# A change to a kernel

A Trainium2 kernel in raw Bass. Each change is traced through the code before it is run; then its result is given, and at the end why.

## The inputs

From the reference program:

~~~python
kernel_name = 'mk_gnn_ffn_d4_gnn_r32_06ce2b'
~~~

The reference program's inputs, by name, type and shape:

~~~text
x: float32 [3125, 256]
src: int32 [50000]
dst: int32 [50000]
edge_attr_50: float32 [50000, 50]
edge_type_8: int32 [50000]
edge_weight: float32 [50000]
node_vec: float32 [3125]
L0_gnn_weight: float32 [8, 8192]
L0_ffn_gate_w: float32 [256, 16]
L0_ffn_gate_b: float32 [16]
L0_ffn_w1: float32 [16, 256, 512]
L0_ffn_b1: float32 [16, 512]
L0_ffn_w2: float32 [16, 512, 256]
L0_ffn_b2: float32 [16, 256]
L0_ffn_gamma: float32 [256]
L0_ffn_beta: float32 [256]
L1_gnn_gat_w: float32 [256, 256]
L1_gnn_gat_a_src: float32 [4, 64]
L1_gnn_gat_a_tgt: float32 [4, 64]
L1_gnn_gat_b: float32 [256]
L1_gnn_ln_local_g: float32 [256]
L1_gnn_ln_local_b: float32 [256]
L1_gnn_ln_global_g: float32 [256]
L1_gnn_ln_global_b: float32 [256]
L1_gnn_ln2_g: float32 [256]
L1_gnn_ln2_b: float32 [256]
L1_gnn_in_proj_w: float32 [512, 256]
L1_gnn_conv_w: float32 [256, 4]
L1_gnn_conv_b: float32 [256]
L1_gnn_x_proj_w: float32 [48, 256]
L1_gnn_dt_proj_w: float32 [256, 16]
L1_gnn_dt_proj_b: float32 [256]
L1_gnn_A_log: float32 [256, 16]
L1_gnn_D_param: float32 [256]
L1_gnn_out_proj_w: float32 [256, 256]
L1_gnn_wl: float32 [256, 256]
L1_gnn_wg: float32 [256, 256]
L1_gnn_ff1_w: float32 [512, 256]
L1_gnn_ff1_b: float32 [512]
L1_gnn_ff2_w: float32 [256, 512]
L1_gnn_ff2_b: float32 [256]
L1_ffn_W_gat: float32 [256, 16]
L1_ffn_att_src: float32 [4, 4]
L1_ffn_att_dst: float32 [4, 4]
L1_ffn_b_gat: float32 [16]
L1_ffn_ln_gamma: float32 [16]
L1_ffn_ln_beta: float32 [16]
L1_ffn_W1: float32 [4, 256, 512]
L1_ffn_b1: float32 [4, 512]
L1_ffn_W2: float32 [4, 512, 256]
L1_ffn_b2: float32 [4, 256]
L1_ffn_edge_index: int32 [2, 32768]
L2_gnn_W: float32 [8, 256, 32]
L2_gnn_a: float32 [8, 64]
L2_ffn_gate_w: float32 [256, 8]
L2_ffn_gate_b: float32 [8]
L2_ffn_w1: float32 [8, 256, 1024]
L2_ffn_b1: float32 [8, 1024]
L2_ffn_w2: float32 [8, 1024, 256]
L2_ffn_b2: float32 [8, 256]
L3_gnn_mlp_w1: float32 [50, 256]
L3_gnn_mlp_b1: float32 [256]
L3_gnn_mlp_w2: float32 [256, 256]
L3_gnn_mlp_b2: float32 [256]
L3_gnn_lin1_w: float32 [256, 256]
L3_gnn_lin2_w: float32 [256, 256]
L3_gnn_lin2_b: float32 [256]
L3_gnn_lin_w: float32 [256, 256]
L3_gnn_lin_b: float32 [256]
L3_ffn_router_w1: float32 [256, 128]
L3_ffn_router_b1: float32 [128]
L3_ffn_router_w2: float32 [128, 6]
L3_ffn_router_b2: float32 [6]
L3_ffn_expert_w1: float32 [6, 256, 256]
L3_ffn_expert_b1: float32 [6, 256]
L3_ffn_expert_w2: float32 [6, 256, 256]
L3_ffn_expert_b2: float32 [6, 256]
L3_ffn_expert_w3: float32 [6, 256, 256]
L3_ffn_expert_b3: float32 [6, 256]
~~~

## The kernel

This version passes the check below. Parts that the changes do not touch are left out, as marked.

~~~python
import math
from contextlib import ExitStack
import numpy as np
import concourse.bass as bass
from concourse import mybir
ALU = mybir.AluOpType
ACT = mybir.ActivationFunctionType
AX_X = mybir.AxisListType.X
F32 = mybir.dt.float32
I32 = mybir.dt.int32
BF16 = mybir.dt.bfloat16
RMAX = bass.bass_isa.ReduceOp.max
ds = bass.ds
N, D, E = 3125, 256, 50000
P = 125
NT = N // P
G = 4
# ... lines 18 to 47 left out
    def ps(self, name, shape, dt=F32):
        self.k.uid += 1
        return self.ctx.enter_context(self.nc.psum_tensor(f"{name}_{self.k.uid}", shape, dt))
# ... lines 51 to 76 left out
def load_all(k, a, x_rows, edge, edge_w, small, ramp_r):
    nc = k.nc
    with stage(k) as s:
        made, loaded = s.sem("made"), s.sem("loaded")
        with s.block() as block:
# ... lines 82 to 91 left out
            def _(pool):
                nc.gpsimd.memset(k.ones[:], 1.0).then_inc(made, 1)
                nc.gpsimd.memset(k.ident[:], 0.0).then_inc(made, 1)
                pool.wait_ge(made, 2)
                nc.gpsimd.affine_select(out=k.ident[:], in_=k.ident[:], compare_op=ALU.not_equal, fill=1.0, base=0,
                                        pattern=[[-1, 128]], channel_multiplier=1).then_inc(made, 1)
                for ramp, base, pattern, by in ((k.ramp_p, 0, [[0, 1]], 1), (k.ramp_p1, 1, [[0, 1]], 1), (k.ramp_t, 0, [[1, NT]], 0), (k.ramp_r1, 1, [[1, P]], 0), (ramp_r, 0, [[1, P]], 0)):
# ... lines 99 to 107 left out
        tri, before, ones = s.sb("tri", [128, 128], BF16), s.sb("before", [KC, 4, EC], BF16), s.sb("ones_b", [128, 128], BF16)
# ... lines 109 to 117 left out
        ps, ps_pos, ps_s = s.ps("ps", [P, 4, 512]), s.ps("ps_pos", [128, 2, 512]), s.ps("ps_s", [128, 512])
# ... lines 119 to 274 left out
def normalise_all(k, rows, cols, eps=EPS):
    nc = k.nc
    with stage(k) as s:
# ... lines 278 to 281 left out
        ps = s.ps("turned", [128, 4, 512])
        chain, var, sd, rows_done, turned, copied = (s.sem(n) for n in ("chain", "var", "sd", "rows_done", "turned", "copied"))
        with s.block() as block:
# ... lines 285 to 308 left out
            def _(pe):
                for t in range(NT):
# ... lines 311 to 313 left out
                    nc.tensor.transpose(ps[:, t % 4, 0:P], rows[:, t, 0:128], k.ident[0:P, 0:P])
                    nc.tensor.transpose(ps[:, t % 4, P:2 * P], rows[:, t, 128:256], k.ident[0:P, 0:P]).then_inc(turned, 1)
# ... lines 316 to 318 left out
    R = 3
# ... lines 320 to 369 left out
            @block.scalar
            def _(act):
                nc.scalar.preload_act_table_set("natural_log_exp_and_others")
                act.wait_ge(w_in, 64)
                for g in range(NGR):
                    b = g % 2
                    if g >= 2:
                        act.wait_ge(hs_done, g - 1)
                    for c in range(2):
                        act.wait_ge(hid_mm, 2 * g + c + 1)
                        nc.scalar.activation(pos[:, b, c, :], ps_h[:, b, c, :], ACT.Relu, bias=b1[:, c:c + 1])
                        ins = nc.scalar.activation(hid[:, b, c, :], ps_h[:, b, c, :], ACT.Abs, bias=b1[:, c:c + 1])
                    ins.then_inc(hid_act, 1)
                    act.wait_ge(hid_act, g + 1)
                    nc.scalar.activation(hid[:, b, :, :], hid[:, b, :, :], ACT.Exp, scale=-1.0).then_inc(hid_exp, 1)
                    act.wait_ge(hid_exp, g + 1)
                    nc.scalar.activation(hid[:, b, :, :], hid[:, b, :, :], ACT.Ln, bias=1.0).then_inc(hid_ln, 1)
            @block.vector
            def _(dve):
                dve.wait_ge(w_in, 64)
                def shifted(g):
                    dve.wait_ge(hid_ln, g + 1)
                    if g >= 2:
                        dve.wait_ge(fil_mm, 2 * (g - 1))
                    nc.vector.scalar_tensor_tensor(hs[:, g % 2, :, :], hid[:, g % 2, :, :], -math.log(2.0), pos[:, g % 2, :, :], ALU.add, ALU.add).then_inc(hs_done, 1)
                shifted(0)
                for g in range(NGR):
                    if g + 1 < NGR:
                        shifted(g + 1)
                    if g >= R:
                        dve.wait_ge(sent[g % R], 16 * G * (g // R))
                    nc.vector.tensor_copy(rec[:, g % R, :, D:RW], fld[:, g * G:(g + 1) * G, :])
                    for h in range(2):
                        dve.wait_ge(fil_mm, 2 * g + h + 1)
                        nc.vector.tensor_tensor(rec[:, g % R, 2 * h:2 * h + 2, 0:D], ps_f[:, g % 2, 2 * h:2 * h + 2, :],
                                                b2[:].unsqueeze(1).to_broadcast([128, 2, D]), ALU.add).then_inc(rec_done, 1)
            @block.gpsimd
            def _(pool):
                for c in range(EC):
                    g, j = c // G, c % G
                    pool.wait_ge(rec_done, 2 * g + j // 2 + 1)
                    rows = min(128, E - c * 128)
                    nc.gpsimd.indirect_dma_start(k.rec, bass.IndirectOffsetOnAxis(slot_i[0:rows, c:c + 1], 0), rec[0:rows, g % R, j, :], None).then_inc(sent[g % R], 16)
                for b in range(R):
                    pool.wait_ge(sent[b], 16 * len([c for c in range(EC) if c // G % R == b]))
class Mlp:
    def __init__(self, n_in, attr, w1, b1, w2, b2):
        self.n_in, self.attr, self.w1, self.b1, self.w2, self.b2 = n_in, attr, w1, b1, w2, b2
def edge_sums(k, table, idx, acc, heads=0, vt=None, cut=None, first=False, ramp_r=None):
    nc = k.nc
    att = heads > 0
    H2 = 2 * heads
    width, row = D + heads, D + H2
    R = 6
    CH, CB = NGB // 8, BLK // 8
    with stage(k) as s:
        msg = s.sb("msg", [128, R, G, row])
        same = s.sb("same", [128, 2, G, P])
        ps = s.ps("ps", [P, G, 512])
        msg_in = [s.sem(f"msg_in{b}") for b in range(R)]
        mm, same_done, added, ready = (s.sem(n) for n in ("mm", "same", "added", "ready"))
        if first:
            raw = s.sb("raw", [128, BLK, 4])
            src_f, src_t, src_r = (s.sb(n, [128, BLK]) for n in ("src_f", "src_t", "src_r"))
            split_i, minus_r = s.sb("split_i", [128, CB], I32), s.sb("minus_r", [128, BLK])
            gap = s.sb("gap", [128, G, P])
            hot_r, hot_t = s.sb("hot_r", [128, 2, G, P], BF16), s.sb("hot_t", [128, 2, G, NT], BF16)
            low = s.sb("low", [NGB, 4, 128])
            ps_n, ps_l = s.ps("ps_n", [P, 512]), s.ps("ps_l", [NGB, 4, 128])
            read, chain, known, hot_rows, hot_tiles, gaps, counted, turned, low_sb, low_out = (
                s.sem(n) for n in ("read", "chain", "known", "hot_rows", "hot_tiles", "gaps", "counted", "turned", "low_sb", "low_out"))
        else:
            off = s.sb("off", [128, 2, G, P])
            off_done = s.sem("off")
        if att:
            lo_rows, pick = s.sb("lo_rows", [128, 2, G * 128]), s.sb("pick", [128, 2, G * 128])
            both = s.sb("both", [128, G, H2])
            ps_v, weight = s.ps("ps_v", [128, 2, 512]), s.ps("weight", [128, G, heads])
            lo_in, pick_done, v_mm, both_done, weighed = [s.sem("lo_in0"), s.sem("lo_in1")], s.sem("pick"), s.sem("v_mm"), s.sem("both"), s.sem("weighed")
        if cut is not None:
            fil, ps_f = s.sb("fil", [128, R, G, D]), s.ps("ps_f", [128, 2, G, D])
            fil_in = [s.sem(f"fil_in{b}") for b in range(R)]
            fil_ps = s.sem("fil_ps")
        zeroed = s.sem("zeroed")
        with s.block() as block:
            @block.sync
            def _(sp):
                if first:
                    fields = k.rec.rearrange("(n p) f -> p n f", p=128)
                    with nc.allow_non_contiguous_dma(reason="four numbers an edge"):
                        for q in range(8):
                            sp.dma_start(raw[:, q * CB:(q + 1) * CB, :], fields[:, q * CB:(q + 1) * CB, D:RW]).then_inc(read, 16)
                            sp.wait_ge(read, 16 * q + 16)
                    sp.wait_ge(low_sb, 1)
                    sp.dma_start(k.lo_r.rearrange("(q c p) -> c q p", q=4, p=128), low[:]).then_inc(low_out, 16)
                    sp.wait_ge(low_out, 16)
                if att:
                    for g in range(NGB):
                        if g >= 2:
                            sp.wait_ge(pick_done, g - 1)
                        sp.dma_start(lo_rows[:, g % 2, :], k.lo_r[g * G * 128:(g + 1) * G * 128].partition_broadcast(128)).then_inc(lo_in[g % 2], 16)
                if cut is not None:
                    for g in range(NGB):
                        if g >= R:
                            sp.wait_ge(fil_ps, g - R + 1)
                        sp.dma_start(fil[:, g % R, :, :], k.rec[g * G * 128:(g + 1) * G * 128, 0:D].rearrange("(j p) f -> p j f", p=128)).then_inc(fil_in[g % R], 16)
            @block.gpsimd
            def _(pool):
                for g in range(NGB):
                    if first and g % CH == 0:
                        pool.wait_ge(known, g // CH + 1)
                    for j in range(G):
                        n = g * G + j
                        if g >= R:
                            pool.wait_ge(mm, n - R * G + 1)
                        nc.gpsimd.indirect_dma_start(msg[:, g % R, j, :], None, table, bass.IndirectOffsetOnAxis(idx[:, n:n + 1], 0)).then_inc(msg_in[g % R], 16)
            @block.tensor
            def _(pe):
                def targets(g):
                    pe.wait_ge(pick_done, g + 1)
                    if g >= 2:
                        pe.wait_ge(both_done, g - 1)
                    _, tiles = nc.values_load_multi_w_load_instructions(k.tile_i[0:1, g * G:(g + 1) * G], [mybir.EngineType.PE], min_val=0, max_val=NT - 1,
                                                                        skip_runtime_bounds_check_because="made as a count of at most 24")
                    for j, t in enumerate(tiles):
                        ins = nc.tensor.matmul(ps_v[:, g % 2, j * H2:(j + 1) * H2], pick[0:P, g % 2, j * 128:(j + 1) * 128], vt[:, ds(t, 1), :].rearrange("p t h -> p (t h)"), start=True, stop=True)
                    ins.then_inc(v_mm, 1)
                def sums(g):
                    if first:
                        pe.wait_ge(msg_in[g % R], 16 * G * (g // R + 1))
                    else:
                        pe.wait_ge(ready, g + 1)
                    pe.wait_ge(same_done, g + 1)
                    for j in range(G):
                        n = g * G + j
                        if g >= 1:
                            pe.wait_ge(added, n - G + 1)
                        nc.tensor.matmul(ps[:, j, 0:width], same[:, g % 2, j, :], msg[:, g % R, j, 0:width], start=True, stop=True).then_inc(mm, 1)
                def count(g):
                    pe.wait_ge(hot_rows, g + 1)
                    pe.wait_ge(hot_tiles, g + 1)
                    for j in range(G):
# ... lines 512 to 525 stand in the diff
                    ins.then_inc(turned, 1)
            @block.scalar
            def _(act):
                if first:
                    for g in range(NGB):
                        if g % CH == 0:
                            act.wait_ge(known, g // CH + 1)
                        if g:
                            act.wait_ge(hot_rows, g)
                        for j in range(G):
                            n = g * G + j
                            ins = nc.scalar.activation(gap[:, j, :], ramp_r[:], ACT.Abs, bias=minus_r[:, n:n + 1])
                        ins.then_inc(gaps, 1)
                        act.wait_ge(gaps, g + 1)
                        if g >= 2:
                            act.wait_ge(counted, g - 1)
                        nc.scalar.activation(hot_r[:, g % 2, :, :], gap[:], ACT.Relu, scale=-1.0, bias=1.0).then_inc(hot_rows, 1)
                    act.wait_ge(turned, 1)
                    nc.scalar.activation(low[:], ps_l[:], ACT.Copy).then_inc(low_sb, 1)
                    return
                for g in range(NGB):
                    b = g % 2
                    for j in range(G):
                        n = g * G + j
                        ins = nc.scalar.activation(off[:, b, j, :], k.ramp_r1[:], ACT.Abs, bias=k.minus_lo1[:, n:n + 1])
                    ins.then_inc(off_done, 1)
                    act.wait_ge(off_done, g + 1)
                    if g >= 2:
                        act.wait_ge(mm, (g - 2) * G + G)
                    if cut is None:
                        nc.scalar.activation(same[:, b, :, :], off[:, b, :, :], ACT.Relu, scale=-1.0, bias=1.0).then_inc(same_done, 1)
                    else:
                        for j in range(G):
                            n = g * G + j
                            ins = nc.scalar.activation(same[:, b, j, :], off[:, b, j, :], ACT.Relu, scale=cut[1][:, n:n + 1], bias=cut[0][:, n:n + 1])
                        ins.then_inc(same_done, 1)
                        act.wait_ge(fil_in[g % R], 16 * (g // R + 1))
                        if g >= 2:
                            act.wait_ge(ready, g - 1)
                        nc.scalar.activation(ps_f[:, b, :, :], fil[:, g % R, :, :], ACT.Copy).then_inc(fil_ps, 1)
            @block.vector
            def _(dve):
                def learn(q, c):
                    at = slice(q * CB, (q + 1) * CB)
                    dve.wait_ge(read, 16 * q + 16)
                    c.step(nc.vector.tensor_copy(idx[:, at], raw[:, at, 0]))
                    c.step(nc.vector.tensor_scalar(k.src_i[:, at], raw[:, at, 1], -1.0, 0.0, ALU.add, ALU.max))
                    c.step(nc.vector.tensor_copy(k.lo1[:, at], raw[:, at, 2]))
                    c.step(nc.vector.tensor_scalar(k.minus_lo1[:, at], raw[:, at, 2], -1.0, None, ALU.mult))
                    c.step(nc.vector.tensor_copy(k.edge_w[:, at], raw[:, at, 3]))
                    c.link(nc.vector.tensor_scalar(src_f[:, at], raw[:, at, 1], -1.0, None, ALU.add))
                    split_index(nc, c, src_f[:, at], src_t[:, at], src_r[:, at], split_i[:])
                    c.link(nc.vector.tensor_scalar(minus_r[:, at], src_r[:, at], -1.0, None, ALU.mult))
                    dve.sem_inc(known, 1)
                def weights(g):
                    if g >= 2:
                        dve.wait_ge(mm, (g - 2) * G + G)
                        dve.wait_ge(counted, g - 1)
                    at = slice(g * G, (g + 1) * G)
                    for j in range(G):
                        n = g * G + j
                        ins = nc.vector.tensor_scalar(same[:, g % 2, j, :], k.ramp_r1[:], k.lo1[:, n:n + 1], k.edge_w[:, n:n + 1], ALU.is_equal, ALU.mult)
                    ins.then_inc(same_done, 1)
                    nc.vector.tensor_tensor(hot_t[:, g % 2, :, :], src_t[:, at].unsqueeze(2).to_broadcast([128, G, NT]),
                                            k.ramp_t[:].unsqueeze(1).to_broadcast([128, G, NT]), ALU.is_equal).then_inc(hot_tiles, 1)
                def picks(g):
                    dve.wait_ge(lo_in[g % 2], 16 * (g // 2 + 1))
                    if g >= 2:
                        dve.wait_ge(v_mm, g - 1)
                    nc.vector.tensor_scalar(pick[:, g % 2, :], lo_rows[:, g % 2, :], k.ramp_p1[:], None, ALU.is_equal).then_inc(pick_done, 1)
                def scaled(g):
                    b = g % R
                    dve.wait_ge(v_mm, g + 1)
                    dve.wait_ge(msg_in[b], 16 * G * (g // R + 1))
                    nc.vector.tensor_tensor(both[:], msg[:, b, :, D:D + H2], ps_v[:, g % 2, 0:G * H2].rearrange("p (g h) -> p g h", g=G), ALU.mult).then_inc(both_done, 1)
                    dve.wait_ge(both_done, g + 1)
                    nc.vector.tensor_tensor(weight[:], both[:, :, 0:heads], both[:, :, heads:H2], ALU.max).then_inc(weighed, 1)
                    dve.wait_ge(weighed, g + 1)
                    nc.vector.tensor_copy(msg[:, b, :, D:D + heads], weight[:])
                    m = msg[:, b, :, 0:D].rearrange("p g (h d) -> p g h d", h=heads)
# ... lines 606 to 637 left out
                if att:
                    picks(0)
                for g in range(NGB):
                    if att:
# ... lines 642 to 674 left out
        ps = s.ps("ps", [P, 512])
# ... lines 676 to 781 left out
def front(k, rows, cols, tokens_d, n_exp, w, bias, mode, choice, router=None, also=(), kept=()):
# ... lines 783 to 786 left out
    with stage(k) as s:
# ... lines 788 to 793 left out
        ps_t, ps = s.ps("ps_t", [128, 4, 512]), s.ps("ps", [P, 512])
# ... lines 795 to 804 left out
        with s.block() as block:
# ... lines 806 to 831 left out
            def _(pe):
                def turn(t):
# ... lines 834 to 836 left out
                    nc.tensor.transpose(ps_t[:, t % 4, 0:P], rows[:, t, 0:128], k.ident[0:P, 0:P])
                    nc.tensor.transpose(ps_t[:, t % 4, P:2 * P], rows[:, t, 128:256], k.ident[0:P, 0:P]).then_inc(turned, 1)
# ... lines 839 to 948 left out
PAIRS, SINGLES = Cut(128, 1), Cut(P, 2)
def most_blocks(chosen, n_exp, cut, capacity=None):
    blocks = (chosen * N + n_exp * (cut.rows - 1)) // cut.rows
    if capacity:
        blocks = min(blocks, n_exp * ((capacity + cut.rows - 1) // cut.rows))
    return blocks + blocks % 2
def route(k, choice, slot_i, block_i, token_i, to_i, n_exp, chosen, blocks, cut, capacity=None, loads=()):
    nc = k.nc
    L = n_exp
    LN, BR = cut.lanes, cut.rows
    oh, wt = choice
    with stage(k) as s:
# ... lines 961 to 963 left out
        earlier = s.sb("earlier", [P, L, NT])
# ... lines 965 to 972 left out
        HB = cut.tiles * blocks
# ... lines 974 to 1085 left out
    STEP, R = 5, 4
# ... lines 1087 to 1277 left out
def block_experts(k, table, token_i, result, block_i, x, blocks, cut, sort=False, shift=None, to_i=None, held=None):
# ... lines 1279 to 1281 left out
    TB, LN, BR = cut.tiles, cut.lanes, cut.rows
    WIDE = held.first if held else x.width
    R = 3
# ... lines 1285 to 1299 left out
    with stage(k) as s:
# ... lines 1301 to 1322 left out
        with s.block() as block:
# ... lines 1324 to 1336 left out
            def _(pe):
                def turn(n):
# ... lines 1339 to 1341 left out
                    for t in range(TB):
                        for half in range(2):
                            ins = nc.tensor.transpose(ps_t[:, n % 2, half * BR + t * LN:half * BR + (t + 1) * LN], rows[:, n % RR, t, half * 128:(half + 1) * 128], k.ident[0:LN, 0:LN])
# ... lines 1345 to 1622 left out
def finish_norm(k, v, add=None, gamma=None, beta=None, to_x=True, width=D, also=()):
# ... lines 1624 to 1682 left out
def turn_all(k, rows, cols):
    nc = k.nc
    with stage(k) as s:
        ps = s.ps("turned", [128, 4, 512])
        turned, copied = s.sem("turned"), s.sem("copied")
        with s.block() as block:
            @block.tensor
            def _(pe):
                for t in range(NT):
                    if t >= 4:
                        pe.wait_ge(copied, t - 3)
                    nc.tensor.transpose(ps[:, t % 4, 0:P], rows[:, t, 0:128], k.ident[0:P, 0:P])
                    nc.tensor.transpose(ps[:, t % 4, P:2 * P], rows[:, t, 128:256], k.ident[0:P, 0:P]).then_inc(turned, 1)
# ... lines 1696 to 1707 left out
        ps = s.ps("ps", [P, 4, 512])
# ... lines 1709 to 1750 left out
def head(k, rows, cols, proj, w, width, table, heads=0, a_src=None, a_tgt=None, vt=None, src_out=None, tgt=None, top_all=None,
# ... lines 1752 to 1759 left out
    with stage(k) as s:
# ... lines 1761 to 1763 left out
        ps_t, ps = s.ps("ps_t", [128, 4, 512]), s.ps("ps", [P, 4, 512])
# ... lines 1765 to 1779 left out
        with s.block() as block:
# ... lines 1781 to 1816 left out
            def _(pe):
                def turn(t):
# ... lines 1819 to 1821 left out
                    nc.tensor.transpose(ps_t[:, t % 4, 0:P], rows[:, t, 0:128], k.ident[0:P, 0:P])
                    nc.tensor.transpose(ps_t[:, t % 4, P:2 * P], rows[:, t, 128:256], k.ident[0:P, 0:P]).then_inc(turned, 1)
# ... lines 1824 to 1909 left out
def divide(k, agg, out, heads, eps, add=None, bias=None, width=D):
# ... lines 1911 to 1951 left out
def local_branch(k, agg, rows, local_d, heads, gamma, beta, table, turned_to):
# ... lines 1953 to 1956 left out
    with stage(k) as s:
# ... lines 1958 to 1962 left out
        got, ps = s.sb("got", [P, 5, D]), s.ps("ps", [128, 4, 512])
# ... lines 1964 to 1968 left out
        with s.block() as block:
# ... lines 1970 to 1985 left out
            def _(pe):
                for t in range(NT):
# ... lines 1988 to 1990 left out
                    nc.tensor.transpose(ps[:, t % 4, 0:P], got[:, t % 5, 0:128], k.ident[0:P, 0:P])
                    nc.tensor.transpose(ps[:, t % 4, P:2 * P], got[:, t % 5, 128:256], k.ident[0:P, 0:P]).then_inc(turned, 1)
# ... lines 1993 to 2053 left out
def global_branch(k, local, y, local_cols, y_cols, local_d, y_d, xn_d, gamma, beta):
# ... lines 2055 to 2057 left out
    with stage(k) as s:
# ... lines 2059 to 2062 left out
        ps = s.ps("turned", [128, 4, 512])
# ... lines 2064 to 2068 left out
        with s.block() as block:
# ... lines 2070 to 2084 left out
            def _(pe):
                def turn(n, rows, t):
                    if n >= 4:
                        pe.wait_ge(copied, n - 3)
                    nc.tensor.transpose(ps[:, n % 4, 0:P], rows[:, t, 0:128], k.ident[0:P, 0:P])
                    nc.tensor.transpose(ps[:, n % 4, P:2 * P], rows[:, t, 128:256], k.ident[0:P, 0:P]).then_inc(turned, 1)
# ... lines 2091 to 2161 left out
        ps = s.ps("ps", [128, 4, 512])
# ... lines 2163 to 2225 left out
def scan_steps(k, xc, dbc, dt, u, dt_w, dt_b):
    nc = k.nc
    CUTS = [(n0, min(n0 + 500, N)) for n0 in range(0, N, 500)]
# ... lines 2229 to 2231 left out
    before = lambda i: sum(len(chunks(j)) for j in range(i))
# ... lines 2233 to 2236 left out
        ps = s.ps("ps", [128, 4, 512])
# ... lines 2238 to 2295 left out
def selective_scan(k, xc, z, dt, u, a_log, d_param):
    nc = k.nc
    SN, CH, R = STATES, 447, 4
    CUTS = [(lo, min(lo + CH, N)) for lo in range(0, N, CH)]
    STEPS = len(CUTS) * SN
    with stage(k) as s:
# ... lines 2302 to 2309 left out
        cut = lambda n: CUTS[n // SN]
        size = lambda n: cut(n)[1] - cut(n)[0]
        both = lambda row, m: row.unsqueeze(1).to_broadcast([128, 2, m])
        with s.block() as block:
            @block.sync
            def _(sp):
# ... lines 2316 to 2318 left out
                for n in range(STEPS):
# ... lines 2320 to 2322 left out
                    lo, hi = cut(n)
                    sp.dma_start(rows[:, n % R, :, 0:hi - lo], k.bc_d[:, n % SN, lo:hi].partition_broadcast(128)).then_inc(row_in[n % R], 16)
            @block.gpsimd
            def _(pool):
                for n in range(STEPS):
                    lo, hi = cut(n)
# ... lines 2329 to 2333 left out
            def _(pe):
                for n in range(STEPS):
# ... lines 2336 to 2339 left out
                    for h in range(2):
                        ins = nc.tensor.matmul(ps_y[:, h, 0:size(n)], k.ident[:], pr[:, n % 2, h, 0:size(n)], start=st == 0, stop=st == SN - 1)
                    ins.then_inc(y_mm, 1)
            @block.scalar
            def _(act):
                def decays(n):
                    lo, hi = cut(n)
# ... lines 2347 to 2407 left out
        ps = s.ps("ps", [P, 2, 512])
# ... lines 2409 to 2443 left out
    Q, GT, J, R = 128, 256, 8, 4
# ... lines 2445 to 2460 left out
        ps_s, ps_q, weighed, ps = s.ps("ps_s", [Q, 2, 2, 512]), s.ps("ps_q", [Q, 512]), s.ps("weighed", [Q, 2, 512]), s.ps("ps", [P, 512])
# ... lines 2462 to 2624 left out
def cutoff(k, cut, minus_cut):
    nc = k.nc
    with stage(k) as s:
        turns_i, q = s.sb("turns", [128, BLK], I32), s.sb("q", [128, BLK])
        chain, red, sines = s.sem("chain"), s.sem("red"), s.sem("sines")
        with s.block() as block:
            @block.vector
            def _(dve):
# ... lines 2633 to 2637 left out
                c.link(nc.vector.tensor_tensor(q[:], cut[:], cut[:], ALU.mult))
                c.link(nc.vector.tensor_scalar(minus_cut[:], q[:], 1.0, -1.0, ALU.mult, ALU.add))
                c.link(nc.vector.tensor_scalar(cut[:], minus_cut[:], -1.0, None, ALU.mult))
            @block.scalar
            def _(act):
                act.wait_ge(red, 1)
                nc.scalar.activation(cut[:], q[:], ACT.Sin, scale=math.pi / 20).then_inc(sines, 1)
def two_linears(k, agg, wa, ba, wb, bb):
# ... lines 2646 to 2648 left out
    with stage(k) as s:
# ... lines 2650 to 2657 left out
        with s.block() as block:
# ... lines 2659 to 2670 left out
            def _(pe):
                def turn(g):
                    for t in range(*GROUPS[g]):
                        if t >= 2:
                            pe.wait_ge(copied, t - 1)
                        nc.tensor.transpose(ps_t[:, t % 2, 0:P], agg[:, t, 0:128], k.ident[0:P, 0:P])
                        nc.tensor.transpose(ps_t[:, t % 2, P:2 * P], agg[:, t, 128:256], k.ident[0:P, 0:P]).then_inc(turned, 1)
# ... lines 2678 to 2755 left out
def routed(k, rows, n_exp, chosen, x, gate_w, gate_b, mode, capacity=None, norm=None, clean=None, out=None, also=(), sort=False, router=None, held_last=False):
    nc = k.nc
    cut = PAIRS if chosen == 2 else SINGLES
    blocks = most_blocks(chosen, n_exp, cut, capacity)
    HB = cut.tiles * blocks
    answered = k.answered[0:2 * N if chosen == 2 else (blocks + 1) * cut.rows, :]
    tensor = lambda n, shape, dt=F32: nc.sbuf_tensor(f"{n}_{x.f}_{n_exp}", shape, dt)
    with tensor("wt", [P, chosen, NT]) as wt, tensor("slot_i", [P, chosen, NT], I32) as slot_i, \
            tensor("token_i", [cut.lanes, HB + 2], I32) as token_i, tensor("to_i", [cut.lanes, HB], I32) as to_i, tensor("block_i", [1, blocks], I32) as block_i:
        with stage(k) as s:
            held = Held(s, x) if held_last else None
            with tensor("oh", [P, chosen, NT, n_exp]) as oh:
                with nc.sbuf_tensor(f"cols_{x.f}_{n_exp}", [128, 2, N], F32) as cols:
                    front(k, rows, cols, k.tokens.rearrange("(t p) f -> p t f", p=P), n_exp, gate_w, gate_b, mode, (oh, wt), router, also, held.loads() if held else ())
                route(k, (oh, wt), slot_i, block_i, token_i, to_i, n_exp, chosen, blocks, cut, capacity)
            block_experts(k, k.tokens, token_i, answered, block_i, x, blocks, cut, sort, norm and norm[1], to_i if chosen == 2 else None, held)
# ... lines 2772 to 2775 left out
def build(nc, a, out, layers=8):
# ... lines 2777 to 2779 left out
    with ctx:
# ... lines 2781 to 2785 left out
        k.ramp_p, k.ramp_t, k.ramp_r1 = keep("ramp_p", [128, 1]), keep("ramp_t", [128, NT]), keep("ramp_r1", [128, P])
        k.ramp_p1 = keep("ramp_p1", [128, 1])
        tgt4, top4 = keep("tgt4", [P, 4, NT]), keep("top4", [P, 4])
        k.ident, k.ones = keep("ident", [128, 128]), keep("ones", [128, 128])
# ... lines 2790 to 2882 left out
        if layers >= 7:
            with sbt("rows_l") as rows, sbt("cols_l", [128, 2, N]) as cols, sbt("proj_l") as proj:
                head(k, rows, cols, proj, a["L3_gnn_lin1_w"], D, d["lin1"])
            with sbt("agg_m") as agg:
                with sbt("cut", [128, BLK]) as cut, sbt("minus_cut", [128, BLK]) as minus_cut:
                    cutoff(k, cut, minus_cut)
                    edge_sums(k, d["lin1"], k.src_i, agg, cut=(cut, minus_cut))
# ... lines 2890 to 2935 left out
~~~

## The check

Each version is built for the chip and then run in the instruction-level simulator with its race detector on. The run must end, and the outputs must be finite and agree with the reference within bounds. A version can fail by a data race, a semaphore race, a deadlock, NaN or inf, wrong values, a read of memory that it has not written, or a refusal by the build. The simulator fills memory that was never written with NaN and refuses most reads of bytes that still belong to an earlier tile. The race detector takes semaphore waits and drains, with what follows from them, as order. Queue order serves between TensorE's matmuls and transposes, except in the row-tile case below; on another engine it does not order a compute instruction's write after an earlier compute instruction's read, whatever the distance. It also counts as data races, when nothing orders them, two engines on one PSUM bank and 32-partition quadrant, reads included; two matmuls from different row tiles of one tiling mode into one bank and quadrant; and two Pool instructions in which different Q7 cores both read or both write the same 16 partitions, the cores being counted from each operand's start partition. A wait on an engine's compute instruction covers its earlier compute instructions. Most reads of SBUF or PSUM bytes last written under another tensor's name are refused, padding included.

## Change 1, to the kernel above

~~~diff
--- before.py
+++ after.py
@@ -512,14 +512,19 @@
                         n = g * G + j
                         ins = nc.tensor.matmul(ps_n[:, 0:NT], hot_r[:, g % 2, j, :], hot_t[:, g % 2, j, :], start=n == 0, stop=n == BLK - 1)
                     ins.then_inc(counted, 1)
+                def spin(n):
+                    for _ in range(n):
+                        nc.tensor.matmul(ps[:, G - 1, 384:384 + P], k.ident[:, 0:P], k.ramp_r1[:], start=True, stop=True)
                 if att:
                     targets(0)
                 for g in range(NGB):
                     if att and g + 1 < NGB:
                         targets(g + 1)
+                    spin(3 if att else 5)
                     sums(g)
                     if first:
                         count(g)
+                    spin(3 if att else 5)
                 if first:
                     for q in range(4):
                         ins = nc.tensor.transpose(ps_l[:, q, :], k.lo1[:, q * NGB:(q + 1) * NGB], k.ident[:])
~~~

### Trace

1. The diff in order.
 - Hunk a adds `spin(n)` in the PE block of `edge_sums`. It issues n matmuls into `ps[:, G - 1, 384:384 + P]`, reading `k.ident[:, 0:P]` and `k.ramp_r1[:]`, with start and stop set and no semaphore.
 - Hunk b calls `spin(3 if att else 5)` before `sums(g)`.
 - Hunk c calls it again after `sums(g)` and, when `first`, after `count(g)`.

2. Shapes. `ps` is `[P, G, 512]` fp32 with G = 4, so each middle index is 2048 bytes, one bank. The spin output is columns 384 to 508 of index 3, which fits the bank. The stationary operand is [128, 125] and the moving one [128, 125], giving a [125, 125] output. Both operands are fp32 in SBUF and start at partition 0. This is a legal matmul, and no space is added.

3. Are the operands written? `k.ident` is made by a memset and `affine_select` in `load_all`. `k.ramp_r1` is in the ramp list there, `(k.ramp_r1, 1, [[1, P]], 0)`. `edge_sums` already reads `k.ramp_r1[:]` on ScalarE and VectorE, and both tensors come from `keep` at build level. Nothing printed in this stage writes either, so these are only reads.

4. Does the spin corrupt sums by value? `sums` writes `ps[:, j, 0:width]`, where `width = D + heads`. With D = 256, columns from 384 stay clear for any head count below 129. `start=True` clears the written bits of all of bank 3, but each sum is one matmul with start and stop, so no partial sum depends on them. The accumulating group of `count` lives in `ps_n`, another bank, and keeps its bits. Values hold.

5. Between TensorE instructions, does the spin meet a matmul on its own bank? Both use full rows, so both are in the same row tile, and queue order serves.

6. Who reads bank 3 on another engine? `sums(g)` waits `pe.wait_ge(added, n - G + 1)` before rewriting bank j, so `added` marks the release of a bank. The reader's lines are in the part left out. The printed ScalarE block is complete and never touches `ps`, and GpSimd has no route to PSUM. So the reader of the sums must be VectorE, and it takes bank 3 after `mm` has counted block 4g + 3.

7. Trip g = 0.
 - The leading spin writes bank 3 before any sum, with no reader in this stage yet.
 - `sums(0)` then issues n = 0 to 3 with no wait on `added`. The last matmul writes `ps[:, 3, 0:width]` and raises `mm` to 4, and VectorE may then read bank 3.
 - For a non-`first` call the trailing spin is next on PE, with no wait at all, and writes bank 3 on partitions 0 to 124, all four quadrants.
 - What would order the read of block 3 before the spin? `added` reaching 4 would, and PE has waited for nothing of it.

8. Does `count(0)` order it when `first`? It waits `hot_rows` 1 and `hot_tiles` 1. `hot_tiles` is raised in `weights(0)`, directly after `same_done`, and `sums(0)` itself waits for `same_done` 1. VectorE's read of block 3 needs `mm` from that same `sums(0)`. On VectorE's in-order queue, a read that waits for `mm` 4 ahead of that `hot_tiles` would also be ahead of nothing that PE waits on as `added`. The adjacent lines of `weights` put the increment before the read, so the wait does not cover it.

9. A middle trip, g = 5. The leading spin comes before `sums(5)`. PE's latest wait on `added` was in `sums(4)` at n = 19, `added` >= 16, which covers blocks up to 15. Block 19 is the last occupant of bank 3 and its read needs `added` >= 20. In the attention case `targets(6)` waits `pick_done` 7 and `both_done` 5, neither of which follows from the add of block 19. The spin is again unordered with the read.

10. The last trip. The trailing spin after `sums(NGB - 1)` follows the final matmul in bank 3, whose read has no later wait on PE. The same conflict stands.

11. Does the column gap rescue it? The Trainium skill's PSUM page says that accesses by two engines to one bank and quadrant collide even at disjoint columns, with reads counted. Columns 384 and up do not separate the spin from a read of 0 to `width`.

12. Weighing. There is no new wait or increment, so neither a deadlock nor a semaphore race can arise, and the build has no objection on shape or space. The expected failure is a PSUM bank conflict on bank 3 of `ps`, between the trailing spin and VectorE's read of block 3, first in the `first` call and then in every later one. It rests on missing order, so no schedule removes it.

Verdict before the run: it fails with a data race (chance of passing: 4 in 100).

### Result

The version failed with a data race.

~~~text
PsumBankConflict: PSUM bank conflict (core 0): DVE READ(ps_100) and the earlier PE WRITE(ps_100) both use PSUM bank 3, partitions 0-31, and nothing orders them: the earlier instruction is PE instruction #1381 and engine DVE is only synchronized with PE instructions through #1368.
Prior Instruction I-8379 :  PE Matmult out=[dt.float32@ps_100_set+1920:[[2048, 125], [1, 125]]] in=[dt.float32@ramp_r1_set:[[125, 128], [1, 125]], dt.float32@ident_set:[[128, 128], [1, 125]]] start_tensor_calc=True stop_tensor_calc=True tile_size=(128, 128) tile_position=(0, 0) 
Current Instruction I-11973 : DVE TensorTensor out=[dt.float32@x_set:R[DVE_tmp_11978][[6400, 125], [1, 256]]] in=[dt.float32@x_set:R[DVE_tmp_11978][[6400, 125], [1, 256]], dt.float32@ps_100_set+1536:[[2048, 125], [1, 256]]] op=AluOpType.add  update:S[added_109]++1
~~~

## Trying a fix

Steps 7, 9 and 11 found it. `ps_100_set+1920` is 3 * 512 + 384, the `spin` output; `ps_100_set+1536` is VectorE's read of the bank 3 sum. VectorE has followed PE through #1368 only, and the spin is #1381. Spins need an unread bank or a wait on `added`.

~~~diff
--- before.py
+++ after.py
@@ -451,4 +451,6 @@
             fil_in = [s.sem(f"fil_in{b}") for b in range(R)]
             fil_ps = s.sem("fil_ps")
+        elif not first:
+            idle = s.ps("idle", [P, 512])
         zeroed = s.sem("zeroed")
         with s.block() as block:
@@ -513,7 +515,15 @@
                         ins = nc.tensor.matmul(ps_n[:, 0:NT], hot_r[:, g % 2, j, :], hot_t[:, g % 2, j, :], start=n == 0, stop=n == BLK - 1)
                     ins.then_inc(counted, 1)
-                def spin(n):
+                def spin(n, released):
+                    if first:
+                        out, width_out = ps_l[:, 0, 0:P], NGB
+                    elif cut is None:
+                        out, width_out = idle[:, 0:P], P
+                    else:
+                        out, width_out = ps[:, G - 1, 384:384 + P], P
+                        if released:
+                            pe.wait_ge(added, released)
                     for _ in range(n):
-                        nc.tensor.matmul(ps[:, G - 1, 384:384 + P], k.ident[:, 0:P], k.ramp_r1[:], start=True, stop=True)
+                        nc.tensor.matmul(out, k.ident[:, 0:width_out], k.ramp_r1[:], start=True, stop=True)
                 if att:
                     targets(0)
@@ -521,9 +531,9 @@
                     if att and g + 1 < NGB:
                         targets(g + 1)
-                    spin(3 if att else 5)
+                    spin(3 if att else 5, g * G)
                     sums(g)
                     if first:
                         count(g)
-                    spin(3 if att else 5)
+                    spin(3 if att else 5, (g + 1) * G)
                 if first:
                     for q in range(4):
~~~

The first call spins in `ps_l`, unread until its transposes overwrite it. Attention calls use one extra bank: 4 + 2 + 1 + 1 = 8. The cutoff call already fills eight, so it waits for `added` before reusing bank 3; the next read's `mm` wait then covers the spins. Left-out VectorE lines could make that wait deadlock, though the likely order adds each group after its own sums. The final unsignalled spins rely on the stage's end as before. Chance of passing: 86 in 100.

The patched version passed the check.

The run confirms that the conflict is gone and that the cutoff waits do not deadlock; the patched version was not run on a chip. It cures the fault and keeps every spin. In the cutoff call it gives up overlap: PE waits for the adds of group g before `sums(g + 1)`. The leading wait repeats the previous trailing one. The forecast guessed at left-out VectorE lines. No run tested a branch alone.

## Why change 1 failed

The deciding rule, from the Trainium skill's PSUM page and the check, is that two engines on one bank and 32-partition quadrant need an order, even at disjoint columns. Before the change, `pe.wait_ge(added, n - G + 1)` stood ahead of each reuse of a bank of `ps`.

A chip would be harmed if the accesses overlapped. The PSUM page reports `PSUM_COLLISION`, status 1004 and wrong data for the reader; not run here.

The trace in hindsight. The verdict was right, and by the real cause. Steps 6, 7, 9 and 11 decided it. Step 6 inferred the reader by ruling out the other engines, because the reader's lines are left out; the DVE read of `ps_100` confirms it. Step 12's "between the trailing spin and VectorE's read of block 3" has the block right but not the spin call that the message names: #1381 is 13 instructions after #1368, the sum of block 3, and `count` takes 4 of them and the trailing spin 5, so it is in the leading spin of the next trip. Its "first in the `first` call" is borne out by the message: the DVE instruction adds 256 columns into `x_set`, while the attention calls add more than 256 and the cutoff call adds into `agg`. Step 9's claim that `pick_done` 7 does not cover the add of block 19 depends on where the left-out VectorE loop calls `picks(6)`, so the printed lines do not settle it for the attention case. Step 8's wording is tangled, but `hot_tiles` 1 follows `same_done` 1 directly in `weights(0)`, so it cannot cover a read that comes after it. The trace named no second fault, and the patched version, which passed, showed none.

To carry over. When filler matmuls are added, check that every access of another engine to their PSUM bank and quadrant is ordered before or after each filler, or give the fillers a bank that no other engine touches meanwhile; unused columns of the same bank and quadrant give no protection.
